# A change to a kernel

A Trainium2 kernel in raw Bass. Each change is traced through the code before it is run; then its result is given, and at the end why.

## The inputs

From the reference program:

~~~python
kernel_name = 'mk_perceiver_d1_seqx_r2_d1a2cd'
~~~

The reference program's inputs, by name, type and shape:

~~~text
x: float32 [8, 128, 512]
ctx_1024: float32 [8, 2048, 512]
L0_xattn_Wq: float32 [512, 512]
L0_xattn_Wk: float32 [512, 512]
L0_xattn_Wv: float32 [512, 512]
L0_xattn_Wo: float32 [512, 512]
L0_attn_key: float32 [1024, 2, 512]
L0_attn_value: float32 [1024, 2, 512]
L0_attn_in_w: float32 [1536, 512]
L0_attn_in_b: float32 [1536]
L0_attn_out_w: float32 [512, 512]
L0_attn_out_b: float32 [512]
L0_ffn_router_w: float32 [8, 512]
L0_ffn_w1: float32 [8, 512, 2048]
L0_ffn_w2: float32 [8, 2048, 512]
~~~

## The kernel

This version passes the check below. Parts that the changes do not touch are left out, as marked.

~~~python
import concourse.bass as bass
from concourse import mybir
from contextlib import ExitStack
from math import sqrt
f32 = mybir.dt.float32
f16 = mybir.dt.float16
bf16 = mybir.dt.bfloat16
i32 = mybir.dt.int32
u32 = mybir.dt.uint32
ALU = mybir.AluOpType
ACT = mybir.ActivationFunctionType
AX = mybir.AxisListType
P = 128
B, T, D = 8, 128, 512
S = 2048
H, HD = 16, 32
EC = D // P
# ... lines 18 to 22 left out
WSCALE = 1024.0
# ... lines 24 to 31 left out
class Steps:
    def __init__(self, eng, sem, base=0):
        self.eng, self.sem, self.base, self.n = eng, sem, base, 0
    def did(self, instruction):
        instruction.then_inc(self.sem, 1)
        self.n += 1
# ... lines 38 to 43 left out
    for sem, value in waits:
        eng.wait_ge(sem, value)
def cross_attention(nc, x, ctxT, wqT, wkT, wvT, woT, wiT, qoT, weights_q, wmax, wscale, x1, x1_stats, ident, ident16, ones, ones16):
    SLOTS = 4
    with ExitStack() as c:
        def sb(name, shape, dt):
            return c.enter_context(nc.sbuf_tensor(name, shape, dt))
        def sem(name):
            return c.enter_context(nc.semaphore(name))
# ... lines 53 to 66 left out
        xt_hi = sb("xt_hi", [P, EC, T], f16)
        xt_lo = sb("xt_lo", [P, EC, T], f16)
# ... lines 69 to 89 left out
        po = c.enter_context(nc.psum_tensor("po", [P, 512], f32))
# ... lines 91 to 103 left out
        xt_ready = sem("xt_ready")
# ... lines 105 to 126 left out
        ot_ready = sem("ot_ready")
        o_ready = sem("o_ready")
# ... lines 129 to 176 left out
        with nc.Block() as block:
            @block.sync
            def _(sp):
# ... lines 180 to 194 left out
                def stack_k(b, g):
# ... lines 196 to 199 left out
                    for row, part in ((0, k_hi), (HD, k_lo), (2 * HD, k_hi)):
                        for j in range(GH):
                            sp.dma_start(ks[row:row + HD, j, :], part[HD * j:HD * j + HD, :]).then_inc(ks_in, 16)
# ... lines 203 to 301 left out
            def _(act):
                def split_w(i):
                    act.wait_ge(w_in[i], 16)
                    act.activation(w_hi[:, W_ORDER[i]], w_stage[i], ACT.Copy, scale=WSCALE).then_inc(w_hi_ready, 1)
                def split_ctx(b, s):
# ... lines 307 to 309 left out
                    act.activation(ctx_hi[:, s // 2, 2 * (s % 2):2 * (s % 2) + 2, :], stage[:, s % SLOTS], ACT.Copy).then_inc(stage_hi, 1)
                def copy_v(b, half, n):
# ... lines 312 to 318 left out
                    act.activation(v_sb[:, half, 2 * n:2 * n + 2, :],
                                   proj[where % 2][:, :].rearrange("p (c d) -> p c d", c=2),
                                   ACT.Copy, scale=1.0 / WSCALE).then_inc(proj_act, 1)
                def split_k(b, g, kb):
# ... lines 323 to 326 left out
                    act.activation(k_hi[:, 512 * kb:512 * kb + 512], proj[where % 2][:, :], ACT.Copy,
                                   scale=1.0 / WSCALE).then_inc(proj_act, 1)
# ... lines 329 to 334 left out
                def set_row(b, g):
                    act.wait_ge(row_ready, 4 * b + g + 1)
                    act.activation(qs[QK:QKM, 4 * g:4 * g + 4, :],
                                   misc[QK:QKM, :].rearrange("p (j t) -> p j t", j=GH), ACT.Copy).then_inc(row_set, 1)
# ... lines 339 to 353 left out
                def split_xt(b):
                    act.wait_ge(xt_ready, b + 1)
                    act.activation(xt_hi[:, :, :], misc[:, :].rearrange("p (c t) -> p c t", c=EC), ACT.Copy).then_inc(xt_split_hi, 1)
                def split_q(b):
# ... lines 358 to 362 left out
                    act.activation(q_hi[:, :, :], misc[:, :].rearrange("p (g t) -> p g t", g=G), ACT.Copy,
                                   scale=1.0 / WSCALE).then_inc(q_split_hi, 1)
# ... lines 365 to 431 left out
            def _(dve):
                steps = Steps(dve, v_step)
                def split_w(i):
                    dve.wait_ge(w_hi_ready, i + 1)
                    dve.scalar_tensor_tensor(w_lo[:, W_ORDER[i]], w_stage[i], WSCALE, w_hi[:, W_ORDER[i]],
                                             ALU.mult, ALU.subtract).then_inc(w_lo_ready, 1)
                def split_ctx(b, s):
                    dve.wait_ge(stage_hi, 8 * b + s + 1)
                    at = (slice(None), s // 2, slice(2 * (s % 2), 2 * (s % 2) + 2))
                    dve.tensor_tensor(ctx_lo[at], stage[:, s % SLOTS], ctx_hi[at], ALU.subtract).then_inc(stage_lo, 1)
                def split_k(b, g, kb):
# ... lines 443 to 445 left out
                    dve.scalar_tensor_tensor(k_lo[part], proj[where % 2][:, :], 1.0 / WSCALE,
                                             k_hi[part], ALU.mult, ALU.subtract).then_inc(k_low, 1)
# ... lines 448 to 456 left out
                def normalise(b):
                    if not (isinstance(b, int) and b == 0):
                        dve.wait_ge(xt_ready, b)
                    dve.tensor_scalar(xn[:, :], x1[:, bass.ds(b, 1), :].rearrange("p a d -> p (a d)"),
                                      mv[:, bass.ds(b, 1), 0], rs[:, bass.ds(b, 1)],
                                      ALU.subtract, ALU.mult).then_inc(xn_ready, 1)
                def split_xt(b):
                    dve.wait_ge(xt_split_hi, b + 1)
                    dve.tensor_tensor(xt_lo[:, :, :], misc[:, :].rearrange("p (c t) -> p c t", c=EC), xt_hi[:, :, :],
                                      ALU.subtract).then_inc(xt_split_lo, 1)
                def split_q(b):
                    dve.wait_ge(q_split_hi, b + 1)
                    dve.scalar_tensor_tensor(q_lo[:, :, :], misc[:, :].rearrange("p (g t) -> p g t", g=G), 1.0 / WSCALE,
                                             q_hi[:, :, :], ALU.mult, ALU.subtract).then_inc(q_split_lo, 1)
# ... lines 471 to 493 left out
                def finish_group(b, g, steps):
# ... lines 495 to 501 left out
                    if g == 0 and not (isinstance(b, int) and b == 0):
                        dve.wait_ge(o_ready, b)
                    dve.tensor_tensor(ot[:, g, :], po[:, 0:T], rden[:, :], ALU.mult).then_inc(ot_ready, 1)
# ... lines 505 to 524 left out
                def add_x(b):
                    dve.wait_ge(o_ready, b + 1)
                    x_b = x1[:, bass.ds(b, 1), :].rearrange("p a d -> p (a d)")
                    dve.tensor_tensor(x_b, misc[:, :], x_b, ALU.add).then_inc(x1_ready, 1)
                def body(b, last, steps):
                    first = first_batch(b)
# ... lines 531 to 614 left out
            def _(pe):
# ... lines 616 to 663 left out
                def scores_for_max(b, g, kb):
# ... lines 665 to 671 left out
                    for j in range(GH):
                        rows = slice(HD * j, HD * j + HD)
# ... lines 674 to 707 left out
                def times_v(b, g, u):
                    w = 32 * b + UNITS * g + u
                    pe.wait_ge(e_ready, w + 1)
                    if u == 0:
                        if not (isinstance(b, int) and b == 0 and g == 0):
                            pe.wait_ge(ot_ready, 4 * b + g)
# ... lines 714 to 740 left out
                def transpose_xn(b):
# ... lines 742 to 746 left out
                    last.then_inc(xt_ready, 1)
# ... lines 748 to 759 left out
                def project_out(b):
                    pe.wait_ge(ot_ready, 4 * b + 4)
# ... lines 762 to 767 left out
                    last.then_inc(o_ready, 1)
# ... lines 769 to 782 left out
                def body(b, last):
                    first = first_batch(b)
# ... lines 785 to 849 left out
def constants(nc, ident, ident16, ones, ones16):
    with ExitStack() as c:
        zeroed = c.enter_context(nc.semaphore("zeroed"))
        made = c.enter_context(nc.semaphore("made"))
        with nc.Block() as block:
            @block.gpsimd
            def _(gp):
                gp.memset(ones[:, :], 1.0).then_inc(made, 1)
                gp.memset(ones16[:, :], 1.0).then_inc(made, 1)
                gp.memset(ident[:, :], 0.0).then_inc(zeroed, 1)
                gp.wait_ge(zeroed, 1)
                gp.affine_select(out=ident[:, :], in_=ident[:, :], compare_op=ALU.not_equal, fill=1.0, base=0,
                                 pattern=[[-1, P]], channel_multiplier=1).then_inc(zeroed, 1)
                gp.wait_ge(zeroed, 2)
                gp.tensor_copy(ident16[:, :], ident[:, :]).then_inc(made, 1)
                gp.wait_ge(made, 3)
E_, F = 8, 2048
TOPK = 2
# ... lines 868 to 873 stand in the diff
ROWS = [min(P, CAP - P * i) for i in range(CT)]
EARLY = 4
LOADED = 1
DROPPED = 4096.0
def quarter(w1, w2, e, s):
    kind, q = ORDER[s]
    src = (w1 if kind == "a" else w2)[bass.ds(e, 1), :, :].rearrange("a r n -> (a r) n")
# ... lines 881 to 883 left out
def split_high(act, stage, stage_in, w_hi, stage_hi, e, s):
    act.wait_ge(stage_in[s % NST], 16 * (2 * e + s // NST + 1))
    act.activation(w_hi[:, s], stage[:, s % NST], ACT.Copy, scale=WSCALE).then_inc(stage_hi, 1)
def split_low(dve, stage, w_hi, w_lo, stage_hi, stage_lo, e, s):
    dve.wait_ge(stage_hi, 8 * e + s + 1)
    dve.scalar_tensor_tensor(w_lo[:, s], stage[:, s % NST], WSCALE, w_hi[:, s],
                             ALU.mult, ALU.subtract).then_inc(stage_lo, 1)
def quantised_self_attention(nc, weights_q, wscale, in_b, out_b, w1, w2, stage, stage_in, x1, x1_stats, ident, ident16):
    NS = 2 * G
    GT = P // B
    MASK_ROWS = GT + 1
    Y_DVE = 3
    with ExitStack() as c:
        def sb(name, shape, dt):
            return c.enter_context(nc.sbuf_tensor(name, shape, dt))
        def sem(name):
            return c.enter_context(nc.semaphore(name))
# ... lines 901 to 906 left out
        xt_hi = sb("xt2_hi", [P, EC, B * T], f16)
        xt_lo = sb("xt2_lo", [P, EC, B * T], f16)
# ... lines 909 to 939 left out
        pb = c.enter_context(nc.psum_tensor("pb", [P, 4, 512], f32))
        pt = [pb[:, 2, :], pb[:, 3, :]]
# ... lines 942 to 946 left out
        xt_ready, xt_hi_ready, xt_lo_ready = sem("xt_ready2"), sem("xt_hi_ready2"), sem("xt_lo_ready2")
# ... lines 948 to 978 left out
        with nc.Block() as block:
            @block.sync
            def _(sp):
                sp.dma_start(wi_q[:, :, :, :], weights_q[:, 0:3, :, :]).then_inc(wi_in, 16)
                sp.dma_start(bqk[:, :], in_b[0:2 * D].rearrange("(c p) -> p c", p=P), allow_slow_non_contiguous=True).then_inc(bias_in, 16)
                sp.dma_start(bv[:, :], in_b[2 * D:3 * D].rearrange("(a d) -> a d", a=1).to_broadcast([P, D])).then_inc(bias_in, 16)
                sp.dma_start(qo_q[:, :, :], weights_q[:, 3, :, :]).then_inc(wo_in, 16)
                sp.dma_start(bo[:, :], out_b.rearrange("(a d) -> a d", a=1).to_broadcast([P, D])).then_inc(bias_in, 16)
                for s in range(NST):
                    sp.dma_start(stage[:, s], quarter(w1, w2, 0, s)).then_inc(stage_in[s], 16)
            @block.gpsimd
            def _(gp):
                def make_constants():
                    for n, value in enumerate((ROUND, -ROUND)):
                        gp.memset(rounds_up[:, n:n + 1], value).then_inc(masks_made, 1)
                    for n, value in enumerate((-512.0, -1.0)):
                        gp.tensor_scalar(pick[:, n, :], ident[:, :], value, 0.0, ALU.mult, ALU.add).then_inc(masks_made, 1)
# ... lines 996 to 999 left out
                    for j in range(GH):
                        rows = slice(HD * j, HD * j + HD)
# ... lines 1002 to 1004 left out
                        gp.tensor_scalar(mask_base[rows, :].rearrange("p (k t) -> p k t", k=B), own, extra, 1.0,
                                         ALU.subtract, ALU.mult).then_inc(masks_made, 1)
# ... lines 1007 to 1014 left out
                for t in range(B):
                    if t >= 2:
                        gp.wait_ge(xt_ready, t - 1)
# ... lines 1018 to 1026 left out
            def _(act):
                act.wait_ge(var_ready, 1)
                act.activation(std[:, :], var[:, :], ACT.Sqrt).then_inc(std_ready, 1)
                for t in range(B):
                    act.wait_ge(xt_ready, t + 1)
                    act.activation(xt_hi[:, :, T * t:T * t + T], pt[t % 2].rearrange("p (c t) -> p c t", c=EC), ACT.Copy).then_inc(xt_hi_ready, 1)
# ... lines 1033 to 1045 left out
                def copy_heads(s):
                    act.wait_ge(pv_done, s + 1)
                    act.activation(in_groups(heads[:, s // 2, :], s), whole(pb[:, s % 2, :]), ACT.Copy, scale=scale["x"][:, :]).then_inc(head_copied, 1)
# ... lines 1049 to 1068 left out
            def _(dve):
# ... lines 1070 to 1102 left out
                for t in range(B):
                    dve.wait_ge(xt_hi_ready, t + 1)
                    dve.tensor_tensor(xt_lo[:, :, T * t:T * t + T], pt[t % 2].rearrange("p (c t) -> p c t", c=EC),
                                      xt_hi[:, :, T * t:T * t + T], ALU.subtract).then_inc(xt_lo_ready, 1)
# ... lines 1107 to 1150 left out
                dve.scalar_tensor_tensor(m_lo[:, :], m_hi[:, :], -512.0, pt[0][:, 0:P], ALU.mult, ALU.add).then_inc(m_split, 1)
                def invert(s):
# ... lines 1153 to 1155 left out
                    dve.reciprocal(rden[:, s % 2, :], pt[0][:, 0:P]).then_inc(rden_ready, 1)
                def normalise(s):
# ... lines 1158 to 1160 left out
                    dve.tensor_tensor(h_s, whole(pt[1]), h_s, ALU.mult).then_inc(head_ready, 1)
# ... lines 1162 to 1186 left out
                first = y[:, 0:Y_DVE, :]
# ... lines 1188 to 1194 left out
            def _(pe):
# ... lines 1196 to 1202 left out
                def transpose_xn(t):
                    pe.wait_ge(xn_ready, t + 1)
                    if t >= 2:
                        pe.wait_ge(xt_lo_ready, t - 1)
                    for e in range(EC):
                        last = pe.transpose(pt[t % 2][:, P * e:P * e + P], xn[:, t % 2, P * e:P * e + P], ident[:, :])
                    last.then_inc(xt_ready, 1)
                transpose_xn(0)
                pe.wait_ge(wi_in, 16)
                for t in range(B):
                    if t + 1 < B:
                        transpose_xn(t + 1)
                    pe.wait_ge(xt_lo_ready, t + 1)
# ... lines 1216 to 1237 left out
                def mask_others(out):
                    for j in range(GH):
                        rows = slice(HD * j, HD * j + MASK_ROWS)
                        pe.matmul(out[:, j, :], mask_l[rows, :], mask_r[rows, :, :].rearrange("p a n -> p (a n)"),
                                  start=True, stop=False, tile_position=(HD * j, 0))
                def scores_for_max(s):
# ... lines 1244 to 1250 left out
                    for i in range(4):
                        for j in range(GH):
                            rows = slice(HD * j, HD * j + HD)
# ... lines 1254 to 1256 left out
                def scores_transposed(s):
# ... lines 1258 to 1262 left out
                    for i in range(4):
                        at = 4 * s + i
                        for j in range(GH):
                            rows = slice(HD * j, HD * j + HD)
                            pe.matmul(pa[:, j, P * i:P * i + P], k_int[rows, s // 2, group(s, i)],
                                      q_int[rows, s // 2, group(s, i)], start=False, stop=False, tile_position=(HD * j, 0))
                        for n, m_part in enumerate((m_hi, m_lo)):
                            for j in range(GH):
                                rows = slice(HD * j, HD * j + HD)
# ... lines 1272 to 1298 left out
                def widen(s):
# ... lines 1300 to 1302 left out
                    for i in range(4):
                        for j in range(GH):
                            rows = slice(HD * j, HD * j + HD)
# ... lines 1306 to 1312 left out
                pe.transpose(pt[0][:, 0:P], mx[:, :, :, :].rearrange("p j s i -> p (j s i)"), ident[:, :]).then_inc(m_turned, 1)
# ... lines 1314 to 1333 left out
def route_and_experts(nc, rwT, w1, w2, stage, w_hi, w_lo, stage_in, stage_hi, stage_lo, x1, slot_i, gates, last_i, last_row, last_rows, xbuf,
                      obuf, out, ident):
    TH = B // 2
    with ExitStack() as c:
        def sb(name, shape, dt):
            return c.enter_context(nc.sbuf_tensor(name, shape, dt))
        def sem(name):
            return c.enter_context(nc.semaphore(name))
# ... lines 1342 to 1361 left out
        before = sb("before", [P, B, E_], f16)
        rank_e = sb("rank_e", [P, B, E_], f32)
        masked = sb("masked", [P, TOPK, B, E_], f32)
# ... lines 1365 to 1368 left out
        send_i = sb("send_i", [P, TOPK, B], i32)
        gap = sb("gap", [P, B], f32)
        e2 = sb("e2", [P, B], f32)
        blank = sb("blank", [P, 2], f32)
# ... lines 1373 to 1386 stand in the diff
        final = sb("final", [P, CT, D], f32)
        ph = [c.enter_context(nc.psum_tensor(f"ph{i}", [P, 512], f32)) for i in range(2)]
        po = [c.enter_context(nc.psum_tensor(f"po3_{i}", [P, 512], f32)) for i in range(EC)]
        pt = [c.enter_context(nc.psum_tensor(f"ptx{i}", [P, 512], f32)) for i in range(2)]
        turned = [pt[0], pt[1], ph[0]]
# ... lines 1392 to 1399 stand in the diff
        low = [pt[0], pt[1], ph[0], ph[1]]
        xg_in = sem("xg_in")
        xt_ready, xt_hi_ready, xt_lo_ready = sem("xg_t_ready"), sem("xg_hi_ready"), sem("xg_lo_ready")
        a_ready = sem("a_ready")
        a_done = sem("a_done")
        h_step, h_ready = sem("h_step"), sem("h_ready")
# ... lines 1406 to 1412 stand in the diff
        step, summed, stored = sem("step5"), sem("summed"), sem("stored")
        final_in, final_ready, final_out = sem("final_in"), sem("final_ready"), sem("final_out")
        rows_out = out.rearrange("b t d -> (b t) d")
        fold_ready = sem("fold_ready")
        share_ready = sem("share_ready")
        share_read = sem("share_read")
        rw_in, zeroed, filled = sem("rw_in"), sem("zeroed3"), sem("filled")
# ... lines 1420 to 1425 left out
        both_ready, rank_ready, gap_ready, exp_ready, send_ready, sent = (
            sem(n) for n in ("both_ready", "rank_ready", "gap_ready", "exp_ready3", "send_ready", "sent"))
        def wait_used(eng, e, s):
# ... lines 1429 to 1431 left out
            else:
                eng.wait_ge(b_done, 4 * (e - 1) + q + 1)
        with nc.Block() as block:
            @block.sync
            def _(sp):
                def load(e, s):
                    if not isinstance(e, int):
                        sp.compute_val(e * (D * F) * 4)
                    wait_each(sp, (stage_hi, 8 * e + s - NST + 1), (stage_lo, 8 * e + s - NST + 1))
                    sp.dma_start(stage[:, s % NST], quarter(w1, w2, e, s)).then_inc(stage_in[s % NST], 16)
# ... lines 1442 to 1449 stand in the diff
                    sp.dma_start(last_rows[P * i:P * i + ROWS[i], :], blank[0:ROWS[i], :]).then_inc(filled, 16)
                for s in range(NST, 8):
                    load(0, s)
                with nc.Fori(1, E_, engines=(mybir.EngineType.SP,), hint_back_edge=True) as e:
                    for s in range(8):
                        load(e, s)
                for t in range(B):
                    sp.wait_ge(summed, t + 1)
                    sp.dma_start(out[t], x1[:, t, :]).then_inc(stored, 16)
# ... lines 1459 to 1472 stand in the diff
                    load_x(e + 1)
                    store(e)
                gp.memset(rw[:, :, :], 0.0).then_inc(zeroed, 1)
                gp.memset(zeros[:, :], 0.0).then_inc(zeroed, 1)
# ... lines 1477 to 1480 left out
                gp.iota(expert_i[:, :], [[1, E_]], base=0, channel_multiplier=0).then_inc(made, 1)
                gp.wait_ge(made, 3)
                gp.affine_select(out=upper[:, :], in_=ones_sq[:, :], compare_op=ALU.is_gt, fill=0.0, base=0,
                                 pattern=[[1, P]], channel_multiplier=-1).then_inc(made, 1)
                gp.iota(place_i[:, :], [[1, CAP]], base=1, channel_multiplier=0).then_inc(made, 1)
                gp.wait_ge(made, 5)
                gp.tensor_copy(place[:, :], place_i[:, :]).then_inc(made, 1)
# ... lines 1488 to 1494 stand in the diff
                    for k in range(TOPK):
                        gp.indirect_dma_start(xbuf, bass.IndirectOffsetOnAxis(ap=send_i[:, k, t:t + 1], axis=0),
                                              xn3[:, t, :], None, bounds_check=E_ * CAP - 1, oob_is_err=False).then_inc(sent, 16)
                gp.wait_ge(sent, 16 * B * TOPK)
                body(0)
                gp.wait_ge(send_ready, 3)
                gp.memset(final[:, :, :], 0.0).then_inc(whose_set, 1)
                gp.memset(whose[:, :, :], DROPPED).then_inc(whose_set, 1)
                for t in range(B):
                    gp.indirect_dma_start(last_rows, bass.IndirectOffsetOnAxis(ap=last_i[:, t:t + 1], axis=0),
                                          last_row[:, t, :], None, bounds_check=CAP - 1, oob_is_err=False).then_inc(sent, 16)
                gp.wait_ge(sent, 16 * B * (TOPK + 1))
                gp.wait_ge(whose_set, 2)
                for i in range(CT):
# ... lines 1509 to 1515 stand in the diff
                                              bass.IndirectOffsetOnAxis(ap=slot_i[:, k, t:t + 1], axis=0)).then_inc(got[t // 4], 16)
                gp.wait_ge(whose_ready, 3)
                gp.wait_ge(stored, 16 * B)
                for i in range(CT):
                    gp.indirect_dma_start(final[:, i, :], None, rows_out,
                                          bass.IndirectOffsetOnAxis(ap=whose_i[:, i:i + 1], axis=0),
                                          bounds_check=B * T - 1, oob_is_err=False).then_inc(final_in, 16)
                for i in range(CT):
                    gp.wait_ge(final_ready, i + 1)
                    gp.indirect_dma_start(rows_out, bass.IndirectOffsetOnAxis(ap=whose_i[:, i:i + 1], axis=0),
                                          final[:, i, :], None, bounds_check=B * T - 1, oob_is_err=False).then_inc(final_out, 16)
                gp.wait_ge(final_out, 16 * CT)
            @block.scalar
            def _(act):
                def split(e, s):
                    if not (isinstance(e, int) and e == 0):
                        wait_used(act, e, s)
                    split_high(act, stage, stage_in, w_hi, stage_hi, e, s)
                def silu(e, q, chunks=range(4)):
                    for f in chunks:
                        n = 16 * e + 4 * q + f
                        act.wait_ge(a_ready, n + 1)
                        if not (isinstance(e, int) and e == 0 and q == 0 and f < 2):
                            act.wait_ge(h_ready, n - 1)
                        act.activation(hf[:, f % 2, :], ph[f % 2][:, 0:CAP], ACT.Silu, scale=1.0 / WSCALE).then_inc(a_done, 1)
# ... lines 1541 to 1561 stand in the diff
                    silu(e, 2)
                    if not last:
                        split(e + 1, 2)
                    silu(e, 3)
                    if not last:
                        for s in (3, 4, 5):
                            split(e + 1, s)
                        split_x(e + 1, range(EC))
                        split(e + 1, 6)
                def read_shares(half):
                    act.wait_ge(share_ready, TH * half + TH)
                    act.activation(shares[:, TH * half:TH * half + TH, :], ps[half][:, :].rearrange("p (t n) -> p t n", t=TH),
                                   ACT.Copy).then_inc(share_read, 1)
# ... lines 1575 to 1578 left out
                for t in range(B):
# ... lines 1580 to 1582 left out
                    act.activation(xt[:, t % 2], pt[t % 2][:, :].rearrange("p (c t) -> p c t", c=EC), ACT.Copy).then_inc(xt_read, 1)
# ... lines 1584 to 1608 left out
            def _(dve):
                def split(e, s):
                    split_low(dve, stage, w_hi, w_lo, stage_hi, stage_lo, e, s)
                def split_h(e, q, chunks=range(4)):
                    if 0 in chunks and not (isinstance(e, int) and e == 0 and q < 2):
                        dve.wait_ge(b_done, 4 * e + q - 1)
                    for f in chunks:
# ... lines 1616 to 1620 left out
                        dve.tensor_tensor(h_lo[:, at, :], hf[:, f % 2, :], h_hi[:, at, :], ALU.subtract).then_inc(h_ready, 1)
                def split_x(e, chunks):
                    for i in chunks:
                        if isinstance(e, int) and e == 0:
                            dve.wait_ge(xt_ready, i + 1)
# ... lines 1626 to 1639 stand in the diff
                    dve.scalar_tensor_tensor(x1[:, t, :], pair[:, t, 0, :], gates[:, 0, t:t + 1], x1[:, t, :],
                                             ALU.mult, ALU.add).then_inc(step, 1)
                    dve.wait_ge(step, t + 2)
                    dve.scalar_tensor_tensor(x1[:, t, :], pair[:, t, 1, :], gates[:, 1, t:t + 1], x1[:, t, :],
                                             ALU.mult, ALU.add).then_inc(summed, 1)
                def body(e, last):
                    split_h(e, 0)
                    split(e, 7)
                    split_h(e, 1)
                    if last:
                        dve.wait_ge(whose_in, 16 * CT)
# ... lines 1651 to 1653 left out
                    if not last:
                        split(e + 1, 0)
                        split(e + 1, 1)
                    split_h(e, 2)
                    if last:
                        for t in range(5):
                            add_pairs(t)
                        for f in range(4):
                            split_h(e, 3, range(f, f + 1))
                            if f < 3:
# ... lines 1664 to 1675 stand in the diff
                    steps.wait()
                def send_rows(half):
                    ts = slice(TH * half, TH * half + TH)
                    for k in range(TOPK):
                        steps.did(dve.tensor_tensor(masked[:, k, ts, :], hot[:, k, ts, :], rank_e[:, ts, :], ALU.mult))
                    steps.wait()
                    do(dve.tensor_reduce(rank[:, :, ts], masked[:, :, ts, :], AX.X, ALU.add))
                    do(dve.tensor_scalar(keep[:, :, ts], rank[:, :, ts], float(CAP), None, ALU.is_lt))
                    do(dve.tensor_scalar(slot[:, :, ts], rank[:, :, ts], float(CAP - 1), None, ALU.min))
                    do(dve.scalar_tensor_tensor(slot[:, :, ts], chosen[:, :, ts], float(CAP), slot[:, :, ts], ALU.mult, ALU.add))
                    do(dve.tensor_scalar(send[:, :, ts], keep[:, :, ts], -DROPPED, DROPPED, ALU.mult, ALU.add))
                    do(dve.tensor_tensor(send[:, :, ts], send[:, :, ts], slot[:, :, ts], ALU.add))
                    dve.tensor_copy(send_i[:, :, ts], send[:, :, ts]).then_inc(send_ready, 1)
                def weigh_rows():
# ... lines 1690 to 1692 left out
                    do(dve.tensor_tensor(gates[:, 1, :], gates[:, 0, :], e2[:, :], ALU.mult))
                    do(dve.tensor_tensor(gates[:, :, :], gates[:, :, :], keep[:, :, :], ALU.mult))
                    in_last = hot[:, :, :, E_ - 1]
                    do(dve.tensor_scalar(other[:, :, :], in_last, -1.0, 1.0, ALU.mult, ALU.add))
                    do(dve.tensor_tensor(late[:, :, :], gates[:, :, :], in_last, ALU.mult))
                    do(dve.tensor_tensor(last_row[:, :, 1], late[:, 0, :], late[:, 1, :], ALU.add))
                    dve.tensor_copy(last_row[:, :, 0], token_i[:, :])
                    do(dve.tensor_tensor(late[:, 0, :], in_last[:, 0, :], in_last[:, 1, :], ALU.add))
                    do(dve.tensor_scalar(late[:, 0, :], late[:, 0, :], -DROPPED, DROPPED, ALU.mult, ALU.add))
                    do(dve.tensor_tensor(late[:, 0, :], late[:, 0, :], rank_e[:, :, E_ - 1], ALU.add))
# ... lines 1703 to 1709 stand in the diff
                for t in range(B):
                    steps.did(dve.bn_stats(st[:, t, :], x1[:, t, :]))
                steps.wait()
                for t in range(B):
                    steps.did(dve.bn_aggr(mv[:, t, :], st[:, t, :]))
# ... lines 1715 to 1718 left out
                for t in range(B):
                    dve.tensor_scalar(xn3[:, t, :], x1[:, t, :], mv[:, t, 0:1], rs[:, t:t + 1],
                                      ALU.subtract, ALU.mult).then_inc(xn_ready, 1)
# ... lines 1722 to 1724 left out
                for t in range(B):
                    dve.wait_ge(xn_hi_ready, t + 1)
                    dve.tensor_tensor(xn_lo[:, t, :], xn3[:, t, :], xn_hi[:, t, :], ALU.subtract).then_inc(picked, 1)
                for half in range(2):
# ... lines 1729 to 1737 left out
                    dve.tensor_tensor(gap[:, ts], top[:, ts, 1], top[:, ts, 0], ALU.subtract).then_inc(gap_ready, 1)
# ... lines 1739 to 1762 left out
                split(0, 2)
                split_h(0, 1)
                split(0, 3)
                split(0, 4)
                split_h(0, 2)
                split(0, 5)
                split(0, 6)
                split_h(0, 3)
# ... lines 1771 to 1786 stand in the diff
            @block.tensor
# ... lines 1788 to 1815 stand in the diff
                        wait_split(e, s)
                        if q == 0:
                            pe.wait_ge(xt_hi_ready, EC * e + EC)
                            pe.wait_ge(xt_lo_ready, EC * e + EC)
                    for f in chunks:
                        n = 16 * e + 4 * q + f
                        if not (isinstance(e, int) and e == 0 and q == 0 and f < 2):
                            pe.wait_ge(a_done, n - 1)
                        n_mm = 0
                        for w_part, x_part in mm_terms(w_hi, w_lo, xt_hi, xt_lo):
                            for i in range(EC):
                                last = pe.matmul(ph[f % 2][:, 0:CAP], w_part[:, s, i, P * f:P * f + P], x_part[:, i, :],
                                                 start=n_mm == 0, stop=n_mm == 3 * EC - 1)
                                n_mm += 1
                        last.then_inc(a_ready, 1)
                def output(e, q, chunks):
                    s = SLOT["b", q]
                    if 0 in chunks:
                        wait_split(e, s)
                        if q == 0 and not (isinstance(e, int) and e == 0):
                            pe.wait_ge(ot_ready, EC * e)
                    for f in chunks:
                        pe.wait_ge(h_ready, 16 * e + 4 * q + f + 1)
                        at = 4 * (q % 2) + f
                        for i in range(EC):
                            for n, (w_part, h_part) in enumerate(mm_terms(w_hi, w_lo, h_hi, h_lo)):
                                last = pe.matmul(po[i][:, 0:CAP], w_part[:, s, f, P * i:P * i + P], h_part[:, at, :],
                                                 start=q == 0 and f == 0 and n == 0, stop=q == FQ - 1 and f == 3 and n == 2)
                    if 3 in chunks:
                        last.then_inc(b_done, 1)
                def last_output(e):
# ... lines 1847 to 1849 left out
                    for i in range(EC):
                        for f in range(4):
                            at = 4 * ((FQ - 1) % 2) + f
                            for n, (w_part, h_part) in enumerate(mm_terms(w_hi, w_lo, h_hi, h_lo)):
                                last = pe.matmul(po[i][:, 0:CAP], w_part[:, s, f, P * i:P * i + P], h_part[:, at, :],
                                                 start=False, stop=f == 3 and n == 2)
                        last.then_inc(b_done, 1)
                        if i:
                            turn_column(e, i - 1)
# ... lines 1859 to 1865 stand in the diff
                        last = pe.transpose(turned[i][0:ROWS[i], P * j:P * j + P], ot_sb[:, j, P * i:P * i + ROWS[i]], ident[:, :])
                        if j == EC - 1:
                            last.then_inc(o_turned, 1)
                def pick_rows():
                    for i in range(EC):
                        for x_part, bank in ((xn_hi, po[i]), (xn_lo, low[i])):
# ... lines 1872 to 1877 left out
                        last.then_inc(xt_ready, 1)
# ... lines 1879 to 1891 left out
                def rank_tokens(half):
# ... lines 1893 to 1897 left out
                    pe.wait_ge(before_ready, TH * half + TH - 1)
# ... lines 1899 to 1901 left out
                for t in range(B):
# ... lines 1903 to 1905 left out
                    for e in range(EC):
                        last = pe.matmul(ps[t // TH][HD * e:HD * e + HD, T * (t % TH):T * (t % TH) + T], rw[:, e, :], xt[:, t % 2, e, :],
                                         start=True, stop=True, tile_position=(0, HD * e))
                    last.then_inc(share_ready, 1)
                    if t == TH + 1:
                        pe.wait_ge(fold_ready, 1)
                        add_shares(0)
                rank_tokens(0)
                add_shares(1)
# ... lines 1915 to 1930 stand in the diff
                    hidden(e, 3)
                    output(e, 2, range(4))
# ... lines 1933 to 1949 stand in the diff
    with ExitStack() as c:
        def sb(name, shape, dt):
            return c.enter_context(nc.sbuf_tensor(name, shape, dt))
        x1 = sb("x1", [P, B, D], f32)
        ident = sb("ident", [P, P], f32)
# ... lines 1955 to 1958 left out
        gates = sb("gates", [P, TOPK, B], f32)
# ... lines 1960 to 1966 left out
        stage_in = [c.enter_context(nc.semaphore(f"w_in{i}")) for i in range(NST)]
        stage_hi, stage_lo = (c.enter_context(nc.semaphore(n)) for n in ("w_hi_ready", "w_lo_ready"))
        with nc.sbuf_tensor("stage_w", [P, NST, EC, 512], f32) as stage:
            quantised_self_attention(nc, weights_q, wscale, in_b, out_b, w1, w2, stage, stage_in, x1, x1_stats,
                                     ident, ident16)
            with nc.sbuf_tensor("w_hi3", [P, 8, EC, 512], f16) as w_hi, nc.sbuf_tensor("w_lo3", [P, 8, EC, 512], f16) as w_lo:
                split = (stage, w_hi, w_lo, stage_in, stage_hi, stage_lo)
                route_and_experts(nc, rwT, w1, w2, *split, x1, slot_i, gates, last_i, last_row, last_rows, xbuf, obuf, out, ident)
def kernel(x, ctx_1024, L0_xattn_Wq, L0_xattn_Wk, L0_xattn_Wv, L0_xattn_Wo, L0_attn_key, L0_attn_value,
           L0_attn_in_w, L0_attn_in_b, L0_attn_out_w, L0_attn_out_b, L0_ffn_router_w, L0_ffn_w1, L0_ffn_w2):
# ... lines 1977 to 1987 stand in the diff
    args = [nc.dram_tensor(n, a.shape, mybir.dt.from_np(a.dtype), kind="ExternalInput").ap() for n, a in arrays.items()]
    args.append(nc.dram_tensor("out_x", (B, T, D), f32, kind="ExternalOutput").ap())
    build_block(nc, *args)
    return run_bass_kernel_spmd(nc, [arrays], core_ids=[0]).results[0]["out_x"]
~~~

## The check

Each version is built for the chip and then run in the instruction-level simulator with its race detector on. The run must end, and the outputs must be finite and agree with the reference within bounds. A version can fail by a data race, a semaphore race, a deadlock, NaN or inf, wrong values, a read of memory that it has not written, or a refusal by the build. The simulator fills memory that was never written with NaN and refuses most reads of bytes that still belong to an earlier tile. The race detector takes semaphore waits and drains, with what follows from them, as order. Queue order serves between TensorE's matmuls and transposes, except in the row-tile case below; on another engine it does not order a compute instruction's write after an earlier compute instruction's read, whatever the distance. It also counts as data races, when nothing orders them, two engines on one PSUM bank and 32-partition quadrant, reads included; two matmuls from different row tiles of one tiling mode into one bank and quadrant; and two Pool instructions in which different Q7 cores both read or both write the same 16 partitions, the cores being counted from each operand's start partition. A wait on an engine's compute instruction covers its earlier compute instructions. Most reads of SBUF or PSUM bytes last written under another tensor's name are refused, padding included.

## Change 1, to the kernel above

~~~diff
--- before.py
+++ after.py
@@ -868,6 +868,8 @@
 CAP = int(1.25 * B * T * TOPK / E_) + 1
 FQ = F // 512
 CT = -(-CAP // P)
+TB = -(-CAP // HD)
+PAD = HD * TB - CAP
 NST = 4
 ORDER = [("a", 0), ("a", 1), ("b", 0), ("a", 2), ("b", 1), ("a", 3), ("b", 2), ("b", 3)]
 SLOT = {item: s for s, item in enumerate(ORDER)}
@@ -1373,14 +1375,14 @@
         token_i = sb("token_i", [P, B], i32)
         other = sb("other", [P, TOPK, B], f32)
         late = sb("late", [P, TOPK, B], f32)
-        xg = sb("xg", [P, CT, D], f32)
+        xg = sb("xg", [P, TB, P], f32)
+        turned_x = sb("turned_x", [P, EC, HD * TB], f32)
         xt_hi = sb("xt3_hi", [P, EC, CAP], f16)
         xt_lo = sb("xt3_lo", [P, EC, CAP], f16)
         hf = sb("hf", [P, 2, CAP], f32)
         h_hi = sb("h_hi", [P, 8, CAP], f16)
         h_lo = sb("h_lo", [P, 8, CAP], f16)
-        ot_sb = sb("ot_sb", [P, EC, CAP], f32)
-        o_sb = sb("o_sb", [P, CT, D], f32)
+        o_sb = sb("o_sb", [P, TB, P], f32)
         pair = sb("pair", [P, B, TOPK, D], f32)
         whose = sb("whose", [P, CT, 2], f32)
         whose_i = sb("whose_i", [P, CT], i32)
@@ -1392,8 +1394,9 @@
         pick = h_lo
         place_i = hf[:, 0, :].bitcast(i32)
         zeros = final[:, 0, :]
-        xt = xg[:, 0:2, :].rearrange("p a (c t) -> p a c t", c=EC)
-        shares = o_sb[:, 0:2, :].rearrange("p a (b t) -> p (a b) t", b=TH)
+        xt = xg[:, 0:2 * EC, :].rearrange("p (a c) t -> p a c t", c=EC)
+        shares = o_sb[:, 0:B, :]
+        ot_sb = turned_x[:, :, 0:CAP]
         halves = pair[:, :, 1, :].bitcast(f16)
         xn_hi, xn_lo = halves[:, :, 0:D], halves[:, :, D:2 * D]
         ps, pl, pr = po[2:4], ph[0], ph[1]
@@ -1406,7 +1409,7 @@
         b_done = sem("b_done")
         ot_ready = sem("ot_sb_ready")
         o_turned = sem("o_turned")
-        o_ready, o_stored = sem("o_sb_ready"), sem("o_stored")
+        o_stored = sem("o_stored")
         whose_in, whose_ready = sem("whose_in"), sem("whose_ready")
         whose_set = whose_ready
         got = [sem(f"got{t}") for t in range(2)]
@@ -1442,8 +1445,8 @@
                 sp.wait_ge(zeroed, 1)
                 sp.dma_start(rw[:, :, 0:E_], rwT.rearrange("(c p) e -> p c e", p=P)).then_inc(rw_in, 16)
                 sp.wait_ge(zeroed, 2)
-                for r in range(CAP, E_ * CAP, P):
-                    n = min(P, E_ * CAP - r)
+                for r in range(CAP, E_ * CAP + PAD, P):
+                    n = min(P, E_ * CAP + PAD - r)
                     sp.dma_start(xbuf[r:r + n, :], zeros[0:n, :]).then_inc(filled, 16)
                 sp.wait_ge(zeroed, 4)
                 for i in range(CT):
@@ -1459,14 +1462,14 @@
             @block.gpsimd
             def _(gp):
                 def load_x(e):
-                    for i in range(CT):
-                        row = e * CAP + P * i
-                        gp.dma_start(xg[0:ROWS[i], i, :], xbuf[bass.ds(row, ROWS[i]), :]).then_inc(xg_in, 16)
+                    rows = xbuf[bass.ds(e * CAP, HD * TB), :].rearrange("(b i) d -> i b d", i=HD)
+                    for r in range(EC):
+                        gp.dma_start(xg[HD * r:HD * r + HD, :, :], rows[:, :, P * r:P * r + P]).then_inc(xg_in, 16)
                 def store(e):
-                    gp.wait_ge(o_ready, CT * e + CT)
-                    for i in range(CT):
-                        row = e * CAP + P * i
-                        gp.dma_start(obuf[bass.ds(row, ROWS[i]), :], o_sb[0:ROWS[i], i, :]).then_inc(o_stored, 16)
+                    gp.wait_ge(ot_ready, EC * e + EC)
+                    rows = obuf[bass.ds(e * CAP, HD * TB), :].rearrange("(b i) d -> i b d", i=HD)
+                    for r in range(EC):
+                        gp.dma_start(rows[:, :, P * r:P * r + P], o_sb[HD * r:HD * r + HD, :, :]).then_inc(o_stored, 16)
                 def body(e):
                     if not (isinstance(e, int) and e == 0):
                         gp.wait_ge(xt_ready, EC * e + EC)
@@ -1488,7 +1491,7 @@
                 for t in range(B):
                     gp.wait_ge(xn_ready, t + 1)
                     gp.tensor_copy(xn_hi[:, t, :], xn3[:, t, :]).then_inc(xn_hi_ready, 1)
-                gp.wait_ge(filled, 16 * (-(-(E_ - 1) * CAP // P) + CT))
+                gp.wait_ge(filled, 16 * (-(-((E_ - 1) * CAP + PAD) // P) + CT))
                 for t in range(B):
                     if t % TH == 0:
                         gp.wait_ge(send_ready, t // TH + 1)
@@ -1509,7 +1512,7 @@
                     gp.dma_start(whose[0:ROWS[i], i, :], last_rows[P * i:P * i + ROWS[i], :]).then_inc(whose_in, 16)
                 with nc.Fori(1, E_ - 1, engines=(mybir.EngineType.Pool,), hint_back_edge=True) as e:
                     body(e)
-                gp.wait_ge(o_stored, 16 * CT * (E_ - 1))
+                gp.wait_ge(o_stored, 16 * EC * (E_ - 1))
                 for t in range(B):
                     for k in range(TOPK):
                         gp.indirect_dma_start(pair[:, t, k, :], None, obuf,
@@ -1541,21 +1544,12 @@
                 def split_x(e, chunks):
                     for i in chunks:
                         act.wait_ge(xt_ready, EC * e + i + 1)
-                        bank = po[i] if isinstance(e, int) and e == 0 else pt[i % 2]
-                        act.activation(xt_hi[:, i, :], bank[:, 0:CAP], ACT.Copy).then_inc(xt_hi_ready, 1)
-                def read_out(e, i):
-                    act.wait_ge(o_turned, CT * e + i + 1)
-                    if i == 0 and not (isinstance(e, int) and e == 0):
-                        act.wait_ge(o_stored, 16 * CT * e)
-                    act.activation(o_sb[0:ROWS[i], i, :], pt[i % 2][0:ROWS[i], :], ACT.Copy).then_inc(o_ready, 1)
+                        rows = po[i] if isinstance(e, int) and e == 0 else turned_x[:, i, :]
+                        act.activation(xt_hi[:, i, :], rows[:, 0:CAP], ACT.Copy).then_inc(xt_hi_ready, 1)
                 def body(e, last):
                     silu(e, 0)
-                    read_out(e - 1, 0)
-                    read_out(e - 1, 1)
                     split(e, 7)
-                    silu(e, 1, range(1))
-                    read_out(e - 1, 2)
-                    silu(e, 1, range(1, 4))
+                    silu(e, 1)
                     if not last:
                         split(e + 1, 0)
                         split(e + 1, 1)
@@ -1626,14 +1620,22 @@
                             dve.tensor_copy(xt_lo[:, i, :], low[i][:, 0:CAP]).then_inc(xt_lo_ready, 1)
                             continue
                         dve.wait_ge(xt_hi_ready, EC * e + i + 1)
-                        dve.tensor_tensor(xt_lo[:, i, :], pt[i % 2][:, 0:CAP], xt_hi[:, i, :], ALU.subtract).then_inc(xt_lo_ready, 1)
-                def read_out(e, by_column):
+                        dve.tensor_tensor(xt_lo[:, i, :], turned_x[:, i, 0:CAP], xt_hi[:, i, :], ALU.subtract).then_inc(xt_lo_ready, 1)
+                def turn_x(e):
+                    dve.wait_ge(xg_in, 16 * EC * e)
+                    for i in range(EC):
+                        dve.transpose(turned_x[:, i, :].rearrange("p (b t) -> p b t", t=HD),
+                                      xg[:, :, HD * i:HD * i + HD]).then_inc(xt_ready, 1)
+                def turn_out(e):
                     dve.wait_ge(b_done, 4 * e + 4)
                     if not (isinstance(e, int) and e == 0):
-                        dve.wait_ge(o_turned, CT * e)
+                        dve.wait_ge(o_stored, 16 * EC * e)
                     for i in range(EC):
-                        if by_column and i:
-                            dve.wait_ge(b_done, 4 * e + 4 + i)
+                        dve.transpose(o_sb[:, :, HD * i:HD * i + HD],
+                                      po[i][:, 0:HD * TB].rearrange("p (b t) -> p b t", t=HD)).then_inc(ot_ready, 1)
+                def read_columns(e):
+                    for i in range(EC):
+                        dve.wait_ge(b_done, 4 * e + 4 + i)
                         dve.tensor_scalar(ot_sb[:, i, :], po[i][:, 0:CAP], 1.0 / WSCALE, None, ALU.mult).then_inc(ot_ready, 1)
                 def add_pairs(t):
                     dve.wait_ge(got[t // 4], 64 * TOPK)
@@ -1664,12 +1666,16 @@
                                 add_pairs(5 + f)
                     else:
                         split(e + 1, 2)
+                        turn_x(e + 1)
                         split_h(e, 3)
                         for s in (3, 4, 5):
                             split(e + 1, s)
                         split_x(e + 1, range(EC))
                         split(e + 1, 6)
-                    read_out(e, last)
+                    if last:
+                        read_columns(e)
+                    else:
+                        turn_out(e)
                 steps = Steps(dve, v_step)
                 def do(instruction):
                     steps.did(instruction)
@@ -1703,7 +1709,8 @@
                     dve.tensor_copy(last_i[:, :], late[:, 0, :])
                     do(dve.tensor_tensor(slot[:, :, :], slot[:, :, :], other[:, :, :], ALU.mult))
                     dve.tensor_copy(slot_i[:, :, :], slot[:, :, :])
-                    dve.tensor_tensor(gates[:, :, :], gates[:, :, :], other[:, :, :], ALU.mult).then_inc(send_ready, 1)
+                    dve.scalar_tensor_tensor(gates[:, :, :], gates[:, :, :], 1.0 / WSCALE, other[:, :, :],
+                                             ALU.mult, ALU.mult).then_inc(send_ready, 1)
                 do(dve.tensor_tensor(fold[:, :], ident[:, 0:E_], ident[:, HD:HD + E_], ALU.add))
                 do(dve.tensor_tensor(fold[:, :], fold[:, :], ident[:, 2 * HD:2 * HD + E_], ALU.add))
                 dve.tensor_tensor(fold[:, :], fold[:, :], ident[:, 3 * HD:3 * HD + E_], ALU.add).then_inc(fold_ready, 1)
@@ -1771,16 +1778,18 @@
                 split(0, 7)
                 split(1, 0)
                 split(1, 1)
+                turn_x(1)
                 split_x(1, range(EC))
                 weigh_rows()
-                for s in range(2, 7):
+                split(1, 2)
+                turn_out(0)
+                for s in range(3, 7):
                     split(1, s)
-                read_out(0, False)
                 with nc.Fori(1, E_ - 1, engines=(mybir.EngineType.DVE,), hint_back_edge=True) as e:
                     body(e, False)
                 body(E_ - 1, True)
                 for i in range(CT):
-                    dve.wait_ge(o_turned, CT * (E_ - 1) + i + 1)
+                    dve.wait_ge(o_turned, i + 1)
                     dve.wait_ge(final_in, 16 * CT)
                     dve.scalar_tensor_tensor(final[0:ROWS[i], i, :], turned[i][0:ROWS[i], :], whose[0:ROWS[i], i, 1:2],
                                              final[0:ROWS[i], i, :], ALU.mult, ALU.add).then_inc(final_ready, 1)
@@ -1788,28 +1797,6 @@
             def _(pe):
                 def wait_split(e, s):
                     wait_each(pe, (stage_hi, 8 * e + s + 1), (stage_lo, 8 * e + s + 1))
-                def transpose_x(e, chunks):
-                    for i in chunks:
-                        if i == 0:
-                            pe.wait_ge(xg_in, 16 * CT * e)
-                            if not (isinstance(e, int) and e < 2):
-                                pe.wait_ge(o_ready, CT * (e - 1))
-                            elif e == 1:
-                                pe.wait_ge(xt_lo_ready, EC)
-                        if i >= 2:
-                            pe.wait_ge(xt_lo_ready, EC * e + i - 1)
-                        for j in range(CT):
-                            last = pe.transpose(pt[i % 2][:, P * j:P * j + ROWS[j]], xg[0:ROWS[j], j, P * i:P * i + P],
-                                                ident[0:ROWS[j], 0:ROWS[j]])
-                        last.then_inc(xt_ready, 1)
-                def transpose_out(e, i):
-                    if i == 0:
-                        pe.wait_ge(ot_ready, EC * e + EC)
-                    if i == 2:
-                        pe.wait_ge(o_ready, CT * e + 1)
-                    for j in range(EC):
-                        last = pe.transpose(pt[i % 2][0:ROWS[i], P * j:P * j + P], ot_sb[:, j, P * i:P * i + ROWS[i]], ident[:, :])
-                    last.then_inc(o_turned, 1)
                 def hidden(e, q, chunks=range(4)):
                     s = SLOT["a", q]
                     if 0 in chunks:
@@ -1859,7 +1846,6 @@
                     turn_column(e, EC - 1)
                 def turn_column(e, j):
                     if j == 0:
-                        pe.wait_ge(o_ready, CT * e)
                         pe.wait_ge(a_done, 16 * e + 16)
                     pe.wait_ge(ot_ready, EC * e + j + 1)
                     for i in range(CT):
@@ -1915,16 +1901,8 @@
                 rank_tokens(1)
                 pick_rows()
                 def body(e, last):
-                    first = isinstance(e, int) and e == 0
-                    hidden(e, 0, range(2))
-                    if not first:
-                        transpose_out(e - 1, 0)
-                        transpose_out(e - 1, 1)
-                    hidden(e, 0, range(2, 4))
-                    hidden(e, 1, range(1))
-                    if not first:
-                        transpose_out(e - 1, 2)
-                    hidden(e, 1, range(1, 4))
+                    hidden(e, 0)
+                    hidden(e, 1)
                     output(e, 0, range(4))
                     hidden(e, 2)
                     output(e, 1, range(4))
@@ -1933,17 +1911,14 @@
                     if last:
                         last_output(e)
                     else:
-                        transpose_x(e + 1, range(2))
-                        output(e, 3, range(2))
-                        transpose_x(e + 1, range(2, 4))
-                        output(e, 3, range(2, 4))
+                        output(e, 3, range(4))
                 body(0, False)
                 with nc.Fori(1, E_ - 1, engines=(mybir.EngineType.PE,), hint_back_edge=True) as e:
                     body(e, False)
                 body(E_ - 1, True)
 def build_block(nc, x, ctxT, wqT, wkT, wvT, woT, wiT, in_b, qoT, out_b, rwT, w1, w2, out):
-    xbuf = nc.dram_tensor("xbuf", [E_ * CAP, D], f32).ap()
-    obuf = nc.dram_tensor("obuf", [(E_ - 1) * CAP, D], f32).ap()
+    xbuf = nc.dram_tensor("xbuf", [E_ * CAP + PAD, D], f32).ap()
+    obuf = nc.dram_tensor("obuf", [(E_ - 1) * CAP + PAD, D], f32).ap()
     weights_q = nc.dram_tensor("weights_q", [P, 4, EC, 512], f16).ap()
     wmax = nc.dram_tensor("wmax", [P, 2], f32).ap()
     last_rows = nc.dram_tensor("last_rows", [CAP, 2], f32).ap()
@@ -1977,11 +1952,16 @@
     import numpy as np
     import concourse.bacc as bacc
     from concourse.bass_utils import run_bass_kernel_spmd
+    def in_blocks(a):
+        return a.reshape(*a.shape[:-1], EC, EC, HD).swapaxes(-3, -2).reshape(a.shape)
+    w1_rows, w2 = np.asarray(L0_ffn_w1).swapaxes(1, 2), np.asarray(L0_ffn_w2)
+    w1_rows = np.concatenate([w1_rows[:1], in_blocks(w1_rows[1:])])
+    w2 = np.concatenate([in_blocks(w2[:-1]), w2[-1:]])
     arrays = {
         "x": x, "ctxT": np.asarray(ctx_1024).transpose(0, 2, 1), "wqT": np.asarray(L0_xattn_Wq).T,
         "wkT": np.asarray(L0_xattn_Wk).T, "wvT": np.asarray(L0_xattn_Wv).T, "woT": np.asarray(L0_xattn_Wo).T,
         "wiT": np.asarray(L0_attn_in_w).T, "in_b": L0_attn_in_b, "qoT": np.asarray(L0_attn_out_w).T,
-        "out_b": L0_attn_out_b, "rwT": np.asarray(L0_ffn_router_w).T, "w1": L0_ffn_w1, "w2": L0_ffn_w2,
+        "out_b": L0_attn_out_b, "rwT": np.asarray(L0_ffn_router_w).T, "w1": w1_rows.swapaxes(1, 2), "w2": w2,
     }
     arrays = {f"in_{n}": np.ascontiguousarray(a) for n, a in arrays.items()}
     nc = bacc.Bacc("TRN2", target_bir_lowering=False, num_devices=1)
~~~

### Trace

1. Hunks in order.
- Constants: CAP = 321, CT = 3, so TB = 11 and PAD = 31, HD*TB = 352.
- SBUF: `xg` and `o_sb` become [128, 11, 128]. `turned_x` [128, 4, 352] is new, and `ot_sb` becomes a view of it.
- Aliases: `xt` and `shares` are re-cut. `o_ready` is removed.
- SP fills PAD more rows of `xbuf`, and the `filled` count changes.
- Pool: `load_x` and `store` use four DMAs each, and the `xg_in` and `o_stored` counts change.
- ACT: `split_x` reads `turned_x`, and `read_out` is gone.
- DVE: `turn_x`, `turn_out` and `read_columns` are new, and gates carry 1/WSCALE.
- PE: `transpose_x` and `transpose_out` are removed, and one `o_ready` wait goes.
- DRAM buffers grow by 31 rows. The host permutes w1 and w2.

2. Are the fill and its count equal? `range(CAP, E_ * CAP + PAD, P)` runs from 321 to 2599, which is 2278 rows and 18 trips, the last of 102 rows. The wait uses ceil((2247+31)/128) = 18, plus CT. Expert 7 loads rows 2247 to 2598, all filled. Expert 1 starts at row 321, also filled. Both match.

3. Do the input features land correctly? `load_x` puts token 32b+i, feature 128r+c at `xg[32r+i, b, c]`. The Trainium skill on VectorE says its transpose works on independent 32×32 blocks. So `turned_x[32r+c, i, 32b+t]` holds token 32b+t, feature 128r+32i+c. `in_blocks` swaps (r,i,c) to (i,r,c), so row 128i+32r+c of w1 holds that same feature. Expert 0 takes rows from `po[i]` in natural order, and `w1_rows[:1]` is left natural. Closed.

4. Do the outputs land correctly? For experts 0 to 6, `po[i][32r+c, token]` is feature 128r+32i+c. `turn_out` writes it to `o_sb[32r+t, b, 32i+c]`, and `store` sends it to column 128r+32i+c. That agrees. Expert 7 keeps w2 natural and uses `read_columns`. The value of obuf is now WSCALE times larger, and `scalar_tensor_tensor(gates..., 1.0 / WSCALE, other...)` divides the gates afterwards. `last_row` is made before that line, and `read_columns` still scales. Closed.

5. Is `xt_ready` safe with PE and DVE both raising it? PE raises it 4 times in `pick_rows`. DVE waits `xt_ready` i+1 in `split_x(0)`, hence 4, before `turn_x(1)` raises it to 8. ACT's wait for 5 can only be met by DVE's first. Ordered.

6. Run the load loop. Pool `body(0)` issues `load_x(1)`, so xg_in = 64. `turn_x(1)` waits 16*4*1 = 64. Pool `body(1)` waits xt_ready 8, which is all four transposes, and then overwrites `xg`. A middle trip e = 3 loads expert 4 after xt_ready 16, and DVE waits 256. The last, e = 6, loads expert 7, and DVE waits 448. All match.

7. Can `turn_x(e+1)` overwrite `turned_x` while `split_x(e)` reads it? ACT's reads are covered by `dve.wait_ge(xt_hi_ready, EC * e + i + 1)`. DVE's own reads end in `xt_lo_ready`. PE's `hidden(e, 0)` waits for it and then raises `a_ready`, and ACT's `silu` waits for that and raises `a_done`. DVE's wait inside `split_h` is in a left-out line, but its `h_hi`/`h_lo` output leads to `h_ready` and PE's `b_done`. `split_h(e, 2)` waits b_done 4e+1, which comes after `hidden(e, 0)`. So the overwrite is ordered by a printed wait.

8. Stores: `turn_out(e)` waits o_stored 64e before writing `o_sb`. `store(e)` waits ot_ready 4e+4. Rows e*321 to e*321+351 overlap the first 31 rows of the next expert. Is that a DRAM race? `store(e+1)` needs `turn_out(e+1)`, which needs o_stored 64(e+1), so the later write follows the earlier landing. The final wait is 64*7 = 448. Closed.

9. PE against the reads of `po`: `output(e, 0)` waits ot_ready 4e, raised by `turn_out(e-1)`. `turn_out(e)` waits b_done 4e+4, after the bank's last matmul. No bank conflict appears. The removed `o_ready` waits guarded ACT's reads of `pt`, and those reads are gone too. `turn_column` still waits a_done for `ph[0]`.

10. Deadlock? At the start DVE does `turn_x(1)`, `split_x(1)`, `weigh_rows`, `split(1, 2)` and then `turn_out(0)`. PE's output(0, 3) needs only h_ready 16 and split(0, 7), both earlier. Pool's `store(0)` waits ot_ready 4, and Pool then waits send_ready 3, which `weigh_rows` has given. In the loop, `turn_x(e+1)` needs `load_x(e+1)`, behind `store(e-1)`, behind the previous trip's `turn_out`. No cycle.

11. Does `turn_out` read only written bytes? It reads `po[i][:, 0:HD * TB]`, columns 0 to 351. The printed expert matmuls write `po[i][:, 0:CAP]`, columns 0 to 320. Who writes columns 321 to 351 under the names `po3_0` to `po3_3`? `ps` is `po[2:4]`. The share matmuls cover `T * (t % TH)` for four values, 512 columns, and `HD * e` for four values, 128 partitions. So `po3_2` and `po3_3` have initialised tails.

12. For `po3_0` and `po3_1` the printed writers are `output`, `last_output` and `pick_rows`. The first two stop at 321. The writes inside `pick_rows` are left out. Its readers take `rows[:, 0:CAP]` and `low[i][:, 0:CAP]`, and its selector `pick = h_lo` is [P, 8, CAP], so a 321-column output is what its operands offer. `pl, pr = ph[0], ph[1]` take other router products, and the turned x uses `pt`. No printed line writes the 31 tail columns of `po3_0` or `po3_1`.

13. Could old bytes serve? The stage before holds PSUM as other tensors such as `pb`. The check refuses most reads of bytes last written under another name, padding included, and never-written bytes are NaN. `first_mm` clears bits and not data by the Trainium skill on PSUM, so it does not initialise the tail either. The transpose keeps those columns as separate tokens of block 10, so real tokens would stay right and the padding rows in obuf would be overwritten or not gathered. The read itself is still made, first in `turn_out(0)` with i = 0.

14. The other tails: `turned_x` columns 321 to 351 are written by `turn_x`. `xg` is loaded in full. `o_sb` would be written in full. Space: `xg` and `o_sb` each shrink from 1536 to 1408 words, while `ot_sb` of 1284 words becomes `turned_x` of 1408, a net fall. The operands of the DVE transpose are f32, from SBUF or PSUM to SBUF.

15. Weighing: layout, scale, counts and ordering close. The one open fault is the read of `po[0][:, 321:352]`, and then of `po[1]`, before any write under that name. It is met on every schedule, at expert 0's evacuation, unless a left-out line fills those columns. The forecast is a refused read of unwritten or foreign PSUM bytes.

Verdict before the run: it reads memory that it has not written, or goes out of bounds (chance of passing: 22 in 100).

### Result

The version read memory that it had not written, or went out of bounds.

~~~text
RuntimeError: Attempt to read data for psum tensor po3_0 (id: 10) accessed memory that's potentially conflicting with
  - pa (line 941, 
~~~

## Trying a fix

Steps 12 and 13 found this: `turn_out(0)` reads columns 321 to 351 of `po3_0`, last written under `pa`, whose entry is cut. A repair must write the tails of `po3_0` and `po3_1` before PE uses those banks; DVE's start, before `fold_ready`, does it.

~~~diff
--- before.py
+++ after.py
@@ -1712,4 +1712,6 @@
                     dve.scalar_tensor_tensor(gates[:, :, :], gates[:, :, :], 1.0 / WSCALE, other[:, :, :],
                                              ALU.mult, ALU.mult).then_inc(send_ready, 1)
+                for i in range(2):
+                    dve.memset(po[i][:, CAP:HD * TB], 0.0)
                 do(dve.tensor_tensor(fold[:, :], ident[:, 0:E_], ident[:, HD:HD + E_], ALU.add))
                 do(dve.tensor_tensor(fold[:, :], fold[:, :], ident[:, 2 * HD:2 * HD + E_], ALU.add))
~~~

Both tails are zeroed, and later matmuls stop at column 320. PE waits `fold_ready` before `pick_rows`, and its `b_done` brings that order back to `turn_out(0)`. No count or space changes. Risks are a left-out earlier use of `po[0]` or `po[1]`, and a later fault in the loop that the first one hid; the traced counts and layouts make both less likely. Chance of passing: 82 in 100.

The patched version passed the check.

The run confirms that zeroing these two tails ends the refused read; the patched version was not run on a chip. The patch cures the fault and gives up no part of the change. "Must write the tails" "before PE uses those banks" is too strong: a memset after `turn_out(0)` waits `b_done`, with its own completion wait, would also serve. "Later matmuls stop at column 320" rests on left-out lines for `pick_rows`.

## Why change 1 failed

The deciding rule comes from the check: most reads of SBUF or PSUM bytes last written under another tensor's name are refused, padding included. Before the change, the printed reads of `po[0]` and `po[1]`, in `read_out` and ACT's `split_x`, took only columns 0 to 320, so no printed line read their tails.

A chip would not be harmed by this read, so the two memsets answer the check's rule and change no gathered row there. The VectorE transpose moves separate 32×32 blocks, so stale columns become only padding tokens. `store(e + 1)` overwrites those of experts 0 to 5, ordered by the `o_stored` wait. Expert 6's land in rows 2247 to 2277, above the highest gathered row, 6*321 + 320 = 2246.

The trace in hindsight. Step 11 decided it, by comparing the 352 columns read with the 321 written and clearing `po[2]` and `po[3]` through the share matmuls. Steps 12 and 13 carried it to the first refused read. Step 12 inferred the width of the `pick_rows` writes from their readers and `pick`, because those lines are left out. The message bears that out for `po3_0`, and the patched version shows that filling two banks suffices. Step 13 offered `pb` only as an example of a previous owner; the message names `pa`. Step 7 ordered the reuse of `turned_x` by a printed wait, and the patched version keeps that code. Step 1 is wrong in one detail: the expression for the `filled` count changes, but its value, 16 * (18 + CT), does not.

To carry over. When a change widens a read, for example by rounding it up to whole 32-column blocks, compare the bytes read with the earlier writes under that tensor's name, tensor by tensor, since an earlier use may fill some tails and not others.
